# A change to a kernel

A Trainium2 kernel in raw Bass. Each change is traced through the code before it is run; then its result is given, and at the end why.

## The kernel

This version passes the check below. Parts that the changes do not touch are left out, as marked.

~~~python
import math
from contextlib import ExitStack
import concourse.bass as bass
from concourse import mybir
from concourse.alu_op_type import AluOpType as ALU
F32 = mybir.dt.float32
U32 = mybir.dt.uint32
I32 = mybir.dt.int32
ACT = mybir.ActivationFunctionType
AX = mybir.AxisListType.X
P = 128
LN_EPS = 1e-5
TOP_K = 8
# ... lines 14 to 25 left out
ORDER_C = [
    (1, "post", "va3", "dve"), (1, "own", "v10", "act"), (1, "own", "v11", "dve"),
# ... lines 28 to 80 left out
        for _, kind, x, of in self.order:
# ... lines 82 to 85 left out
    def out(self, j, name):
        if isinstance(j, int) and j < 0:
            return 0
        kind = next(k for _, k, x, _ in self.order if x == name)
        return self.before(j + {"pre": -1, "post": 1, "own": 0}[kind], name) + 1
    def run(self, hooks, i, h, par, first=False, last=False):
        for slot, kind, name, _ in self.order:
# ... lines 93 to 100 left out
def walk(eng, n_seq, body):
    body(0, 0, True, False)
    body(1, 1, False, False)
    with eng.Fori(1, n_seq // 2 - 1) as pair:
# ... lines 105 to 108 left out
def bcast(v, n, p=P):
    return v.rearrange("(o n) -> o n", o=1).to_broadcast([p, n])
# ... lines 111 to 114 left out
def experts_shape(t):
    NB, NQ, _ = t["x"].shape
    E = t["L1_ffn_W_up"].shape[0]
    cap = -(-NB * NQ // P) * P + P
    tiles = (TOP_K * NB * NQ + (P - 1) * E) // P
# ... lines 120 to 123 left out
    NB, NQ, D = t["x"].shape
    H = 16
# ... lines 126 to 142 left out
        chosen=sb("chosen", [NQ, E]),
# ... lines 144 to 149 left out
    NB, NQ, D = t["x"].shape
# ... lines 151 to 164 left out
        NB, NQ, D = t["x"].shape
# ... lines 166 to 170 left out
def load_sequence(sp, t, to, j, par, x_free=None, ctx_free=None):
# ... lines 172 to 182 left out
def setup(nc, t, w, bank, first):
    NB, NQ, D = t["x"].shape
    H, CC = 16, D // P
    DK0 = D // H
    E = t["L1_ffn_W_up"].shape[0]
    with ExitStack() as es:
# ... lines 189 to 193 left out
        CAP, _ = experts_shape(t)
# ... lines 195 to 329 left out
def layer0_phase(nc, t, w, bank, arriving, x1pre_d, ctxT_d, rows_d):
    x, ctx = t["x"], t["ctx_512"]
    NB, NQ, D = x.shape
    NK = ctx.shape[1]
    H, CC = 16, D // P
# ... lines 335 to 340 left out
    uses = Lanes(ORDER_A, NB)
# ... lines 342 to 368 left out
    with ExitStack() as es:
# ... lines 370 to 379 left out
        xln, x1ln = sb("xln", [NQ, D]), sb("x1ln", [NQ, D])
# ... lines 381 to 383 left out
        CAP, _ = experts_shape(t)
# ... lines 385 to 399 left out
        lane_full, lane_free = ({lane: sem(f"{lane}_lane_{a}") for lane in lane_bank} for a in ("full", "free"))
        x_stats, x_rstd, x_normed, xres_ready = sem("x_stats"), sem("x_rstd"), sem("x_normed"), sem("xres_ready")
        y_stats, y_rstd, y_normed = sem("y_stats"), sem("y_rstd"), sem("y_normed")
        spare_set, updated, padded, cf_made = sem("spare_set"), sem("updated"), sem("padded"), sem("cf_made")
        def wait_kept(eng, i, n):
            by_dve, by_act = kept(i, n)
            wait(eng, kept_dve, by_dve)
            wait(eng, kept_act, by_act)
        def freed(eng, j, name):
            wait(eng, lane_free[uses.lane[name]], uses.out(j, name))
        with nc.Block() as block:
            @block.sync
            def _(sp):
                def load(j, par):
                    def x_free():
                        wait(sp, x_normed, j - 1)
                        wait(sp, xres_ready, j - 1)
                    load_sequence(sp, t, arriving, j, par, x_free, lambda: freed(sp, j - 2, "ctxT"))
                def store(p):
                    freed(sp, p, "h_in")
                    sp.dma_start(seq(x1pre_d, p), stage[:]).then_inc(stored, 16)
# ... lines 421 to 434 left out
                def body(i, par, first, last):
                    if not (isinstance(i, int) and i + 2 >= NB):
                        load(i + 2, par)
                    if not last:
                        pass_on(i + 1)
                    if not first:
                        store(i - 1)
# ... lines 442 to 446 left out
                store(NB - 1)
# ... lines 448 to 452 left out
            def _(pe):
# ... lines 454 to 473 left out
                def left(mm, name):
                    mm.then_inc(lane_full[uses.lane[name]], 1)
# ... lines 476 to 557 left out
                hooks = {"xT": transposed("xT", xln, x_normed), "ctxT": ctx_transposed, "wo": wo, "lnT": transposed("lnT", x1ln, y_normed),
# ... lines 559 to 596 left out
                mm.then_inc(lane_full["act"], 1)
            def full(eng, lane, n):
                eng.wait_ge(lane_full[lane], n + 1)
                return lane_bank[lane]
            def room_in_pT(eng, i, n):
                wait(eng, lane_full["dve"], uses.out(i - 1, f"va{n // 8}"))
            @block.scalar
            def _(act):
# ... lines 605 to 612 left out
                def keep_turned(i, n):
                    act.wait_ge(turned, H * i + n + 1)
                    room_in_pT(act, i, n)
                    nc.scalar.copy(pT[:, n % PT_RING, :], pt_bank[n % 2][:, :KC * NQ]).then_inc(kept_act, 1)
                def keep_lnT(p, par, n):
                    misc = full(act, "act", n)
                    nc.scalar.copy(flat(x1T[:]), misc[:, :CC * NQ]).then_inc(lane_free["act"], 1)
# ... lines 620 to 625 left out
                def inverse(v):
                    def f(p, par, n):
                        misc = full(act, "act", n)
                        freed(act, p - 1, f"va{v}")
                        nc.scalar.copy(rT[:, v, :], misc[:, :NQ]).then_inc(lane_free["act"], 1)
# ... lines 631 to 640 left out
                def h_into(p, par, n):
                    misc = full(act, "act", n)
                    wait(act, stored, 16 * p)
                    nc.scalar.copy(stage[:, D:2 * D], misc[:NQ, :D]).then_inc(lane_free["act"], 1)
# ... lines 645 to 672 left out
            def _(dve):
# ... lines 674 to 681 left out
                def inverse(i, par, v):
# ... lines 683 to 687 left out
                    nc.vector.tensor_copy(rexp[:, v, :].rearrange("q (h d) -> q h d", d=DK),
                                          rinv[:, heads].unsqueeze(2).to_broadcast([NQ, H // NV, DK])).then_inc(expanded, 1)
# ... lines 690 to 695 left out
                def moments(src, st, j, counted):
                    nc.vector.bn_stats(st[:, 0:6], src).then_inc(counted, 1)
                    wait_apart(dve, counted, 3 * j + 1, spare)
                    nc.vector.bn_aggr(st[:, 6:8], st[:, 0:6]).then_inc(counted, 1)
                    dve.wait_ge(counted, 3 * j + 2)
                    nc.vector.tensor_scalar(st[:, 8:9], st[:, 7:8], LN_EPS, None, ALU.add).then_inc(counted, 1)
# ... lines 702 to 712 left out
                def norm_y(p):
                    norm(stage[:, 0:D], x1ln, stats[:, 1, :], p, y_rstd, y_normed)
# ... lines 715 to 721 left out
                def keep_v(cs):
                    def f(j, par, n):
# ... lines 724 to 726 left out
                        wait(dve, lane_full["dve"], uses.out(j - 2, "va1"))
# ... lines 728 to 742 left out
                def keep_q(j, par, n):
# ... lines 744 to 746 left out
                    for e in range(2):
                        ins = nc.vector.scalar_tensor_tensor(out=qT[par][:, :, e, :], in0=both, scalar=w["half"][:, e:e + 1],
                                                             in1=w["bq0h"][:, e, :].unsqueeze(2).to_broadcast([P, CC, NQ]),
# ... lines 750 to 820 left out
            def _(pool):
                def power(st, j, counted, rstd):
                    pool.wait_ge(counted, 3 * j + 3)
# ... lines 824 to 835 left out
                nc.gpsimd.memset(nowhere[:, D:D + 1], float(NB * NQ * TOP_K)).then_inc(nowhere_made, 1)
# ... lines 837 to 852 left out
def layer1_phase(nc, t, w, bank, x1pre_d, ctxT_d, rows_d, x3_d, wdn, wup, table_d, table, beyond, all_landed, in_wq):
    x, ctx = t["x"], t["ctx_512"]
    NB, NQ, D = x.shape
    NK = ctx.shape[1]
    H, CC = 16, D // P
# ... lines 858 to 865 left out
    uses = Lanes(ORDER_C, NB)
# ... lines 867 to 873 left out
    N_PLACED = 5 + TOP_K
# ... lines 875 to 882 left out
    for one, other in ([("xT", "q0"), ("xT", "q1"), ("va3", "wo"), ("wo", "lnT"), ("lnT", "router"), ("lnT", "shared_up"),
# ... lines 884 to 889 left out
    with ExitStack() as es:
# ... lines 891 to 906 left out
        x1ln = sb("x1ln", [NQ, D])
        xT, x1T = sb("xT", [P, CC, NQ]), sb("x1T", [P, CC, NQ])
        stage, x3 = sb("stage", [NQ, D]), sb("x3", [NQ, D])
# ... lines 910 to 916 left out
        placing, w8 = sb("placing", [NQ, 2 + TOP_K, E]), sb("w8", [NQ, 2 * TOP_K])
        slot_w = sb("slot_w", [NQ, TOP_K])
        ids = es.enter_context(nc.sbuf_tensor("ids", [NQ, TOP_K], U32))
        numbers = es.enter_context(nc.sbuf_tensor("numbers", [NQ, TOP_K], I32))
        rows = sb("rows", [NQ, TOP_K, D + 2])
        rows_last = flat(pT[:])[:NQ, :TOP_K * (D + 2)].rearrange("q (k d) -> q k d", k=TOP_K)
        ids_last, slot_w_last = in_wq([NQ, TOP_K]).bitcast(U32), in_wq([NQ, TOP_K])
        CAP, N = experts_shape(t)
        CH = -(-N // P)
# ... lines 926 to 931 left out
        overlaps = flat(pT[:])[:, TOP_K * (D + 2):TOP_K * (D + 2) + CH * P]
        counted, made, tau_made, spread = sem("counted"), sem("made"), sem("tau_made"), sem("spread")
# ... lines 934 to 939 left out
        lane_full, lane_free = ({lane: sem(f"{lane}_lane_{a}") for lane in lane_bank} for a in ("full", "free"))
        x_stats, x_rstd, x_normed, xres_ready = sem("x_stats"), sem("x_rstd"), sem("x_normed"), sem("xres_ready")
        y_stats, y_rstd, y_normed = sem("y_stats"), sem("y_rstd"), sem("y_normed")
        spare_set, prob_padded = sem("spare_set"), sem("prob_padded")
        h_in_ready, h_ready, x2_ready = sem("h_in_ready"), sem("h_ready"), sem("x2_ready")
        routed, sig_exp, kept_rows = sem("routed"), sem("sig_exp"), sem("kept_rows")
        placed, scattered, shared, shared_exp = sem("placed"), sem("scattered"), sem("shared"), sem("shared_exp")
        wdn_in, numbered, renumbered, weighted = sem("wdn_in"), sem("numbered"), sem("renumbered"), sem("weighted")
        def wait_kept(eng, i, n):
            by_dve, by_act = kept(i, n)
            wait(eng, kept_dve, by_dve)
            wait(eng, kept_act, by_act)
        def freed(eng, j, name):
            wait(eng, lane_free[uses.lane[name]], uses.out(j, name))
        def all_freed(eng, j, *names):
            for of in lane_bank:
                mine = [name for name in names if uses.lane[name] == of]
                if mine:
                    freed(eng, j, later(*mine))
        with nc.Block(no_gpsimd_drain=True) as block:
            @block.sync
            def _(sp):
                def load(j, par):
                    wait(sp, x_normed, j - 1)
                    wait(sp, xres_ready, j - 1)
                    sp.dma_start(xt[par][:], seq(x1pre_d, j)).then_inc(x_in[par], 16)
                    all_freed(sp, j - 2, *(f"k{p}" for p in range(PAIRS)), *(f"v0{c}" for c in range(KC)))
                    all_freed(sp, j - 2, *(f"v1{c}" for c in range(KC)))
                    sp.dma_start(ctxT[par][:], ctxT_d[bass.ds(j, 1)].rearrange("o p k -> (o p) k")).then_inc(ctx_in[par], 16)
                def store(p):
                    freed(sp, p, "shared_down")
                    sp.dma_start(seq(x3_d, p), x3[:]).then_inc(x3_out, 16)
                load(0, 0)
                load(1, 1)
                for e in range(0, E, 8):
                    sp.dma_start(wdn[:, e:e + 8, :], t["L1_ffn_W_down"][e:e + 8].rearrange("e p d -> p e d")).then_inc(wdn_in, 16)
                def body(i, par, first, last):
                    if not (isinstance(i, int) and i + 2 >= NB):
                        load(i + 2, par)
                    if not first and not last:
                        store(i - 1)
                for i in range(NB):
                    body(i, i % 2, i == 0, i == NB - 1)
                def experts_up(group):
                    e = 16 * group
                    for c in range(CC):
                        sp.dma_start(wup[:, e:e + 16, c * P:(c + 1) * P],
# ... lines 987 to 995 stand in the diff
                experts_up(3)
                sp.wait_ge(made, N_TABLE)
                sp.dma_start(table_d.rearrange("(c p) k -> p c k", p=P), tab).then_inc(tab_out, 16)
                sp.wait_ge(tab_out, 16)
                sp.dma_start(table, table_d.rearrange("(o n) k -> o (n k)", o=1)).then_inc(tab_in, 16)
                store(NB - 1)
                sp.wait_ge(wdn_in, 16 * (E // 8))
                sp.wait_ge(x3_out, 16 * NB)
                sp.wait_ge(wup_in, 16 * (E // 16) * CC)
                sp.wait_ge(tab_in, 16)
            @block.tensor
            def _(pe):
                def scores(i, par, g):
                    wait(pe, exped, H * i + 4 * g)
                    all_freed(pe, i, f"q{g // 2}", f"k{2 * g}", f"k{2 * g + 1}")
                    for r in range(4):
                        rows_of = slice(DK * (r % 2), DK * (r % 2) + DK)
                        p = 2 * g + r // 2
                        pe.matmul(s_bank[r][:NQ, :NK], qT[par][rows_of, p, :], kT[par][rows_of, p, :],
                                  start=True, stop=True).then_inc(scored, 1)
                def turn(i, n):
                    wait_kept(pe, i, n - 1)
                    pe.wait_ge(exped, H * i + n + 1)
                    for c in range(KC):
                        mm = pe.transpose(pt_bank[n % 2][:, c * NQ:(c + 1) * NQ],
                                          prob[:, n % RING, c * P:(c + 1) * P], ident[:NQ, :NQ])
                    mm.then_inc(turned, 1)
                def lane(name, n):
                    wait(pe, lane_free[uses.lane[name]], n)
                    return lane_bank[uses.lane[name]]
                def other_lane(name, j, before):
                    if uses.lane[before] != uses.lane[name]:
                        freed(pe, j, before)
                def left(mm, name):
                    mm.then_inc(lane_full[uses.lane[name]], 1)
# ... lines 1031 to 1114 left out
                hooks = {"xT": transposed("xT", xln, x_normed), "wo": wo, "lnT": transposed("lnT", x1ln, y_normed),
# ... lines 1116 to 1122 left out
                pe.wait_ge(prob_padded, 1)
                scores(0, 0, 0)
                def next_scores(i, par, g, last):
                    if g + 1 < NT:
                        scores(i, par, g + 1)
                    elif not last:
                        scores(i + 1, 1 - par, 0)
                def body(i, par, first, last):
                    for g in range(NT):
                        n = 4 * g
                        uses.run(hooks, i, n, par, first, last)
                        next_scores(i, par, g, last)
                        uses.run(hooks, i, n + 1, par, first, last)
                        turn(i, n)
                        turn(i, n + 1)
                        uses.run(hooks, i, n + 2, par, first, last)
                        turn(i, n + 2)
                        turn(i, n + 3)
                        uses.run(hooks, i, n + 3, par, first, last)
                for i in range(NB):
                    body(i, i % 2, i == 0, i == NB - 1)
                def count():
                    pe.wait_ge(exped, H * NB)
                    pe.matmul(bank[0][:, :E], w["ones"][:NQ, :], w["chosen"][:], start=True, stop=False)
                    pe.matmul(bank[0][:, :E], w["ones"][:NQ, :], rt[:, 4, :], start=False, stop=True).then_inc(counted, 1)
                rank_alone = hooks["rank"]
                def rank_and_count(p, par, n):
                    rank_alone(p, par, n)
                    count()
                hooks["rank"] = rank_and_count
                uses.run(hooks, NB, None, 0, last=True)
                for c in range(CH):
                    pe.wait_ge(made, N_MADE - CH + c + 1)
# ... lines 1156 to 1162 stand in the diff
                return lane_bank[lane]
            def valued(eng, i, g):
                wait(eng, lane_full["dve"], uses.out(i, f"va{g}"))
            def room_in_pT(eng, i, n):
                g = n // 4 - PT_RING // 4
                valued(eng, i if g >= 0 else i - 1, g % NT)
            def room_in_vals(eng, j, half):
                valued(eng, j - 1, 2 * half + 1)
            @block.scalar
            def _(act):
                def exponentials(i, par, n):
                    r = n % 4
                    act.wait_ge(maxed, H * i + n + 1)
                    if n == 0:
                        wait(act, inverted, NT * (i - 1))
                    wait(act, turned, H * i + n + 1 - RING)
                    nc.scalar.activation(prob[:, n % RING, :NK], s_bank[r][:NQ, :NK], ACT.Exp, bias=nmax[:, r:r + 1],
                                         accum_out=rsum[:, par, n:n + 1]).then_inc(exped, 1)
                def keep_turned(i, n):
                    act.wait_ge(turned, H * i + n + 1)
                    room_in_pT(act, i, n)
                    nc.scalar.copy(pT[:, n % PT_RING, :], pt_bank[n % 2][:, :KC * NQ]).then_inc(kept_act, 1)
                def q(g):
                    def f(j, par, n):
                        misc = full(act, "act", n)
                        wait(act, scored, H * (j - 1))
                        nc.scalar.activation(flat(qT[par][:, 4 * g:4 * g + 4, :]), misc[:, :4 * NQ], ACT.Copy,
                                             scale=float(DK) ** -0.5).then_inc(lane_free["act"], 1)
                    return f
                def k(p):
                    def f(j, par, n):
                        misc = full(act, "act", n)
                        wait(act, scored, H * (j - 1))
                        nc.scalar.copy(kT[par][:, p, :], misc[:, :NK]).then_inc(lane_free["act"], 1)
                    return f
                def v(half, c):
                    def f(j, par, n):
                        misc = full(act, "act", n)
                        room_in_vals(act, j, half)
                        nc.scalar.copy(vals[:KEYS[c][1], c, half * HALF:(half + 1) * HALF], misc[:KEYS[c][1], :HALF]).then_inc(lane_free["act"], 1)
                    return f
                def inverse(g):
                    def f(p, par, n):
                        misc = full(act, "act", n)
                        freed(act, p if g >= 2 else p - 1, f"va{(g - 2) % NT}")
                        nc.scalar.copy(rT[:, g % 2, :], misc[:, :2 * NQ]).then_inc(lane_free["act"], 1)
# ... lines 1209 to 1216 left out
                def shared_exps(p, par, n):
                    misc = full(act, "act", n)
                    wait(act, shared, 3 * p)
                    nc.scalar.copy(z[:], misc[:, :NQ]).then_inc(lane_free["act"], 1)
                    act.wait_ge(lane_free["act"], n + 1)
                    nc.scalar.activation(sig[:, 0, :], z[:], ACT.Exp, scale=-1.0).then_inc(shared_exp, 1)
                hooks = {f"q{g}": q(g) for g in range(2)} | {f"k{p}": k(p) for p in range(PAIRS) if uses.lane[f"k{p}"] == "act"}
                hooks |= {f"v{half}{c}": v(half, c) for half in range(2) for c in range(KC) if uses.lane[f"v{half}{c}"] == "act"} | {f"r{g}": inverse(g) for g in range(NT)}
                hooks |= {"router": lambda p, par, n: sigmoid_exp(p), "shared_up": shared_exps}
                tanh_h(0)
                uses.run(hooks, -1, None, 1, first=True)
                for n in range(4):
                    exponentials(0, 0, n)
                def next_exponentials(i, par, n, last):
                    if n + 4 < H:
                        exponentials(i, par, n + 4)
                    elif not last:
                        exponentials(i + 1, 1 - par, n + 4 - H)
                def tanhs(i, n, last):
                    if n == 0 and not last:
                        tanh_h(i + 1)
                def body(i, par, first, last):
                    for g in range(NT):
                        n = 4 * g
                        tanhs(i, n, last)
                        uses.run(hooks, i, n, par, first, last)
                        next_exponentials(i, par, n, last)
                        tanhs(i, n + 1, last)
                        uses.run(hooks, i, n + 1, par, first, last)
                        keep_turned(i, n)
                        keep_turned(i, n + 1)
                        next_exponentials(i, par, n + 1, last)
                        tanhs(i, n + 2, last)
                        uses.run(hooks, i, n + 2, par, first, last)
                        next_exponentials(i, par, n + 2, last)
                        next_exponentials(i, par, n + 3, last)
                        tanhs(i, n + 3, last)
                        uses.run(hooks, i, n + 3, par, first, last)
                        keep_turned(i, n + 2)
# ... lines 1256 to 1261 stand in the diff
                def maximum(i, n):
                    r = n % 4
                    dve.wait_ge(scored, H * i + n + 1)
                    nc.vector.tensor_reduce(nmax[:, r:r + 1], s_bank[r][:NQ, :NK], AX, ALU.max, negate=True).then_inc(maxed, 1)
                def keep_turned(i, n):
                    dve.wait_ge(turned, H * i + n + 1)
                    room_in_pT(dve, i, n)
                    nc.vector.tensor_copy(pT[:, n % PT_RING, :], pt_bank[n % 2][:, :KC * NQ]).then_inc(kept_dve, 1)
                def inverse(i, par, g):
                    heads = slice(4 * g, 4 * g + 4)
                    dve.wait_ge(exped, H * i + 4 * g + 4)
                    nc.vector.reciprocal(rinv[:, heads], rsum[:, par, heads]).then_inc(inverted, 1)
                    dve.wait_ge(inverted, NT * i + g + 1)
                    freed(dve, i if g >= 2 else i - 1, f"r{(g - 2) % NT}")
                    nc.vector.tensor_copy(rexp[:, g % 2, :].rearrange("q (h d) -> q h d", d=DK),
                                          rinv[:, heads].unsqueeze(2).to_broadcast([NQ, 4, DK])).then_inc(expanded, 1)
                def normalise(g):
                    def f(i, par, n):
                        misc = full(dve, "dve", n)
                        freed(dve, i, f"r{g}")
                        nc.vector.tensor_tensor(flat(oT[par][:, 2 * g:2 * g + 2, :]), misc[:, :2 * NQ], rT[:, g % 2, :],
                                                ALU.mult).then_inc(lane_free["dve"], 1)
                    return f
                def moments(src, st, j, counted):
                    nc.vector.bn_stats(st[:, 0:6], src).then_inc(counted, 1)
                    wait_apart(dve, counted, 3 * j + 1, spare)
                    nc.vector.bn_aggr(st[:, 6:8], st[:, 0:6]).then_inc(counted, 1)
                    dve.wait_ge(counted, 3 * j + 2)
                    nc.vector.tensor_scalar(st[:, 8:9], st[:, 7:8], LN_EPS, None, ALU.add).then_inc(counted, 1)
                def norm(src, dst, st, j, rstd, done):
                    dve.wait_ge(rstd, j + 1)
                    nc.vector.tensor_scalar(dst[:], src, st[:, 6:7], st[:, 9:10], ALU.subtract, ALU.mult).then_inc(done, 1)
                def h_sum(j, par):
# ... lines 1295 to 1309 left out
                def norm_y(p):
                    wait(dve, kept_rows, p)
                    norm(stage[:], x1ln, stats[:, 1, :], p, y_rstd, y_normed)
# ... lines 1313 to 1353 left out
                def choose(p):
                    step = counter(routed, N_ROUTER, p, 2)
                    step(nc.vector.max(rts[:, 0:TOP_K], rt[:, 2, :]))
                    step(nc.vector.match_replace(rt[:, 3, :], rts[:, 0:TOP_K], rt[:, 2, :], GONE))
# ... lines 1358 to 1370 left out
                def place_in(p, par, n):
# ... lines 1372 to 1376 left out
                    step(nc.vector.max(w8[:, 0:TOP_K], placing[:, 1, :]), False)
                def pick(p, ks):
                    for k in ks:
                        nc.vector.scalar_tensor_tensor(out=placing[:, 2 + k, :], in0=placing[:, 1, :], scalar=w8[:, k:k + 1], in1=rt[:, 6, :],
                                                       op0=ALU.is_equal, op1=ALU.mult,
                                                       accum_out=w8[:, TOP_K + k:TOP_K + k + 1]).then_inc(placed, 1)
                def place_end(p):
                    nc.vector.tensor_tensor(w["chosen"][:], w["chosen"][:], rt[:, 4, :], ALU.add).then_inc(placed, 1)
                    if p < NB - 1:
                        wait(dve, scattered, 16 * TOP_K * p)
                    nc.vector.tensor_scalar(ids[:] if p < NB - 1 else ids_last, w8[:, 0:TOP_K], -1.0, None, ALU.add).then_inc(placed, 1)
                    dve.wait_ge(placed, N_PLACED * p + N_PLACED - 1)
                    nc.vector.tensor_scalar(slot_w[:] if p < NB - 1 else slot_w_last, w8[:, TOP_K:], g_tanh[:NQ, 3:4], None, ALU.mult).then_inc(placed, 1)
# ... lines 1390 to 1397 left out
                def keep_x3(p, par, n):
                    misc = full(dve, "dve", n)
                    wait(dve, x3_out, 16 * p)
                    nc.vector.scalar_tensor_tensor(out=x3[:], in0=misc[:NQ, :D], scalar=g_tanh[:NQ, 3:4],
# ... lines 1402 to 1408 left out
                parts_y = [(2, moments_y), (4, norm_y), (9, choose), (11, sigmoids), (12, weigh), (9, shared_silu),
                           (15, lambda p: pick(p, range(0, 2))), (14, lambda p: pick(p, range(2, 6))),
                           (13, lambda p: pick(p, range(6, 8))), (15, place_end)]
# ... lines 1412 to 1463 left out
                def tile_counts():
                    dve.wait_ge(counted, 1)
                    dve.wait_ge(tau_made, 1)
                    step(nc.vector.memset(final[:, E:], float(E * CAP)))
                    step(nc.vector.tensor_copy(tau, tau_i))
                    step(nc.vector.tensor_scalar(tiles_i[:, 0, :], bank[0][:, :E], float(P - 1), None, ALU.add))
                    step(nc.vector.tensor_scalar(final[:, :E], bank[0][:, :E], -float(P), 0.0, ALU.add, ALU.max))
                    step(nc.vector.scalar_tensor_tensor(out=final[:, :E], in0=final[:, :E], scalar=-1.0, in1=w["region"][:], op0=ALU.add, op1=ALU.add))
                def tile_table():
                    step(nc.vector.tensor_scalar(tiles_i[:, 1, :], tiles_i[:, 0, :], P.bit_length() - 1, None, ALU.arith_shift_right))
                    step(nc.vector.tensor_copy(tiles, tiles_i[:, 1, :]))
                    step(nc.vector.tensor_tensor_scan(upto, w["ones"][:, :E], tiles, 0.0, ALU.mult, ALU.add))
                    step(nc.vector.tensor_scalar(ahead, tiles, -float(P), float(CAP), ALU.mult, ALU.add))
                    step(nc.vector.tensor_tensor(more, final[:, 1:], final[:, :E], ALU.subtract))
                    for c in range(CH):
                        for to, of in enumerate((w["ones"][:, :E], ahead, more)):
                            step(nc.vector.scalar_tensor_tensor(out=picked, in0=upto, scalar=tau[:, c:c + 1], in1=of,
                                                                op0=ALU.is_le, op1=ALU.mult, accum_out=found[:, to, c:c + 1]))
                    step(nc.vector.tensor_scalar(tab[:, :, 0], found[:, 0, :], float(E - 1), None, ALU.min))
                    step(nc.vector.scalar_tensor_tensor(out=found[:, 3, :], in0=tau, scalar=float(P), in1=found[:, 1, :], op0=ALU.mult, op1=ALU.add))
                    step(nc.vector.scalar_tensor_tensor(out=found[:, 2, :], in0=found[:, 2, :], scalar=final[:, 0:1], in1=found[:, 3, :],
                                                        op0=ALU.add, op1=ALU.min))
                    step(nc.vector.tensor_copy(tab[:, :, 1], found[:, 2, :]))
                    assert done[0] == N_TABLE
                def overlapped():
                    step(nc.vector.tensor_scalar(all_landed, upto[0:1, E - 1:E], float(RESULTS), None, ALU.add))
                    step(nc.vector.tensor_tensor(found[:, 3, :], found[:, 3, :], found[:, 2, :], ALU.subtract))
                    for c in range(CH):
                        step(nc.vector.tensor_scalar(overlaps[:, c * P:(c + 1) * P], ident[:], found[:, 3, c:c + 1], None, ALU.mult))
                    assert done[0] == N_MADE
                    dve.wait_ge(spread, 1)
                    nc.vector.tensor_scalar(beyond, bank[1][:, :CH * P], tau[:, 0:1], float(NOWHERE), ALU.is_gt, ALU.mult)
                done = [0]
                post("va3")
                post("wo")
                moments_y(p)
                norm_y(p)
                post("lnT")
                post("router")
                choose(p)
# ... lines 1504 to 1512 stand in the diff
                overlapped()
            @block.gpsimd
            def _(pool):
                def power(st, j, counted, rstd):
                    pool.wait_ge(counted, 3 * j + 3)
                    nc.gpsimd.tensor_tensor(st[:, 9:10], st[:, 8:9], w["neg_half"][:NQ, :], ALU.pow).then_inc(rstd, 1)
                def residual_x(j, par):
                    pool.wait_ge(x2_ready, j + 1)
                    freed(pool, j - 2, "wo")
                    nc.gpsimd.tensor_tensor(xres[par][:], xt[par][:, 0:D], w["tgbo"][1][:NQ, :], ALU.add).then_inc(xres_ready, 1)
                def fill(p):
                    pool.wait_ge(y_normed, p + 1)
                    wait(pool, scattered, 16 * TOP_K * p)
                    nc.gpsimd.tensor_copy(rows[:, :, 0:D], x1ln[:].unsqueeze(1).to_broadcast([NQ, TOP_K, D])).then_inc(kept_rows, 1)
                    if not (isinstance(p, int) and p == 0):
                        nc.gpsimd.tensor_scalar(rows[:, :, D], rows[:, :, D], float(NQ * TOP_K), None, ALU.add).then_inc(renumbered, 1)
                def weighted_rows(p):
                    if not (isinstance(p, int) and p == 0):
                        pool.wait_ge(renumbered, p)
                    pool.wait_ge(kept_rows, p + 1)
                    pool.wait_ge(placed, N_PLACED * (p + 1))
                    nc.gpsimd.tensor_copy(rows[:, :, D + 1], slot_w[:]).then_inc(weighted, 1)
                    pool.wait_ge(weighted, p + 1)
                def spaced(p, k):
                    pool.wait_ge(exped, H * (p + 2) + 6 + 5 * k // 4)
                def scatter(p, ks, apart=True):
                    for k in ks:
                        if apart:
                            spaced(p, k)
                        nc.gpsimd.indirect_dma_start(rows_d, bass.IndirectOffsetOnAxis(ap=ids[:, k:k + 1], axis=0),
                                                     rows[:, k, :], None).then_inc(scattered, 16)
                def before(j, par):
                    power(stats[:, 0, :], j, x_stats, x_rstd)
                    residual_x(j, par)
                def after(p):
                    power(stats[:, 1, :], p, y_stats, y_rstd)
                    if not (isinstance(p, int) and p == 0):
                        weighted_rows(p - 1)
                        scatter(p - 1, range(TOP_K))
                    fill(p)
                nc.gpsimd.iota(numbers[:], pattern=[[1, TOP_K]], base=0, channel_multiplier=TOP_K).then_inc(numbered, 1)
                pool.wait_ge(numbered, 1)
                nc.gpsimd.tensor_copy(rows[:, :, D], numbers[:]).then_inc(numbered, 1)
                pool.wait_ge(numbered, 2)
                before(0, 0)
                def body(i, par, first, last):
                    if not last:
                        before(i + 1, 1 - par)
                    if not first:
                        after(i - 1)
                for i in range(NB):
                    body(i, i % 2, i == 0, i == NB - 1)
                p = NB - 1
                nc.gpsimd.iota(tau_i, pattern=[[P, CH]], base=0, channel_multiplier=1).then_inc(tau_made, 1)
                weighted_rows(p - 1)
# ... lines 1568 to 1580 stand in the diff
                for k in range(TOP_K):
                    nc.gpsimd.indirect_dma_start(rows_d, bass.IndirectOffsetOnAxis(ap=ids_last[:, k:k + 1], axis=0),
                                                 rows_last[:, k, :], None).then_inc(scattered, 16)
                pool.wait_ge(scattered, 16 * TOP_K * NB)
def expert_phase(nc, t, w, bank, rows_d, results_d, x3_d, out, table, beyond, all_landed, wup, wdn):
    NB, NQ, D = t["x"].shape
    E = t["L1_ffn_W_up"].shape[0]
    CAP, N = experts_shape(t)
    RB = 8
    TURN = 16
    RES = RESULTS
    DEST = 16
    HID, STAGE, DOWN = 4, 4, 4
    CC = D // P
    with ExitStack() as es:
        def sem(name):
            return es.enter_context(nc.semaphore(name))
        def sb(name, shape):
            return es.enter_context(nc.sbuf_tensor(name, shape, F32))
        LATE = N - TURN + 2
        xr = sb("xr", [P, RB, D + 2])
        in_wo, in_wk, in_wv = pieces(w["wo1"]), pieces(w["wk1"]), pieces(w["wv1"])
        staged_w = [w["tgbo"][0][:], w["tgbo"][1][:], w["cf"][:], in_wo([P, D])]
        xrT = [flat(w["sup"][:]), w["sdn"][:]]
        hidT = in_wo([P, HID, P])
        LATE_IN_WO = 4
        xr_late = [in_wo([P, D + 2]) for _ in range(LATE_IN_WO)]
        xr_late += [sb(f"xr_late{n}", [P, D + 2])[:] for n in range(N - LATE - LATE_IN_WO)]
        res = [of([P, D]) for of in (in_wk, in_wv) for _ in range(RES // 2)]
        x_in = [sem(f"rows_in{b}") for b in range(RB)]
        late_in = [sem(f"late_rows_in{b}") for b in range(N - LATE)]
        res_out = [sem(f"results_out{b}") for b in range(RES)]
        x_turned, xT_out, upped, silued = sem("x_turned"), sem("xT_out"), sem("upped"), sem("silued")
# ... lines 1614 to 1616 left out
        OWN = NB * NQ // P
        RUN, GAP = 4 * D, 8
        GROUP = RUN // D
        assert OWN * P == NB * NQ and OWN % GROUP == 0 and TOP_K * D == 2 * RUN
        in_wup, in_wdn = pieces(wup), pieces(wdn)
        EACH = E * D // (2 * (RUN + GAP))
        got = [of([P, 2, RUN + GAP]) for of in (in_wup, in_wdn) for _ in range(EACH)]
        GOT = len(got)
        x3 = sb("x3_in", [P, OWN // GROUP, RUN + GAP])
        x3_here, written = sem("x3_here"), sem("written")
# ... lines 1627 to 1634 left out
        def pe_sums(n):
            return sum(on_pe(m) for m in range(n))
        def summed_by(n):
            return (piled, pe_sums(n + 1)) if on_pe(n) else (added, dve_sums(n + 1))
        results = results_d.rearrange("(p t h k) d -> p t h (k d)", p=P, t=OWN, h=2)
        groups = "b q d -> (b q d)"
        x3_rows = x3_d.rearrange(groups).rearrange("(p g r) -> p g r", p=P, r=RUN)
        out_rows = out.rearrange(groups).rearrange("(p g r) -> p g r", p=P, r=RUN)
        def tiles(body):
            def f(eng):
                for b in range(TURN):
                    body(b, b)
                with eng.Fori(1, N // TURN - 1) as m:
                    for b in range(TURN):
                        body(m * TURN + b, b)
                for b in range(TURN):
                    body(N - TURN + b, b)
            return f
        def inside(n):
            return not isinstance(n, int) or 0 <= n < N
        def late(n):
            return isinstance(n, int) and n >= LATE
        def rows_of(n, b):
            return xr_late[n - LATE] if late(n) else xr[:, b % RB, :]
        def passes(n, b, ring):
            return (n - b % ring) * (16 // ring)
        def from_table(engine, n, column, most):
            return nc.values_load(table[0:1, bass.ds(n * 2 + column, 1)], engines=(engine,), min_val=0, max_val=most,
                                  skip_runtime_bounds_check_because="the table is made with a minimum against this bound")
        with nc.Block() as block:
            @block.sync
            def _(sp):
                def load(n, b):
# ... lines 1668 to 1686 stand in the diff
                    if n >= GOT:
                        by, done = summed_by(n - GOT)
                        sp.wait_ge(by, done)
                    sp.dma_start(got[n % GOT][:, :, :RUN], results[:, n]).then_inc(arrived[n % GOT], 16)
            @block.gpsimd
            def _(pool):
                for n in range(N):
                    pool.wait_ge(res_made, n + 1)
                    nc.gpsimd.indirect_dma_start(results_d, bass.IndirectOffsetOnAxis(ap=dest[:, n % DEST:n % DEST + 1], axis=0),
                                                 res[n % RES], None, bounds_check=results_d.shape[0] - 1,
                                                 oob_is_err=False).then_inc(res_out[n % RES], 16)
                for b in range(RES):
                    pool.wait_ge(res_out[b], 16 * (N // RES))
                for b in range(RES):
                    nc.gpsimd.memset(nothing[:, b:b + 1], 0.0).then_inc(res_made, 1)
            @block.tensor
            def _(pe):
                def turn_rows(n, b):
                    if late(n):
                        pe.wait_ge(late_in[n - LATE], 16)
                    else:
                        pe.wait_ge(x_in[b], passes(n, b, RB) + 16)
                    for c in range(CC):
                        mm = pe.transpose(bank[b % 2][:, c * P:(c + 1) * P], rows_of(n, b)[:, c * P:(c + 1) * P], ident[:])
                    mm.then_inc(x_turned, 1)
                def up(n, b):
                    pe.wait_ge(xT_out, n + 1)
                    pe.wait_ge(w_staged, n + 1)
                    for c in range(CC):
                        mm = pe.matmul(bank[2 + b % 2][:, :P], staged_w[b % STAGE][:, c * P:(c + 1) * P],
                                       xrT[b % 2][:, c * P:(c + 1) * P], start=(c == 0), stop=(c == CC - 1))
                    mm.then_inc(upped, 1)
                def down(n, b, e):
# ... lines 1720 to 1723 left out
                def round(base):
# ... lines 1725 to 1729 left out
                    for b in range(TURN):
# ... lines 1731 to 1745 left out
                with nc.tensor.Fori(1, N // TURN - 1) as m:
                    round(m * TURN)
                round(N - TURN)
                down(N - 1, (N - 1) % RB, from_table(mybir.EngineType.PE, N - 1, 0, E - 1))
                pe.wait_ge(xT_out, N)
                pe.wait_ge(x3_here, 16 * (OWN // GROUP))
                for n in range(OWN):
# ... lines 1753 to 1757 left out
                    pe.matmul(to, ident[:], x3[:, n // GROUP, n % GROUP * D:(n % GROUP + 1) * D], start=True, stop=False)
                    for h in range(2):
                        for k in range(GROUP):
                            mm = pe.matmul(to, ident[:], one[:, h, k * D:(k + 1) * D], start=False, stop=(h == 1 and k == GROUP - 1))
                    mm.then_inc(piled, 1)
            @block.vector
            def _(dve):
# ... lines 1765 to 1774 left out
                dve.wait_ge(x3_here, 16 * (OWN // GROUP))
                for n in range(OWN):
# ... lines 1777 to 1780 left out
                    nc.vector.tensor_tensor(one[:, 0, :RUN], one[:, 0, :RUN], one[:, 1, :RUN], ALU.add).then_inc(summed, 1)
                    dve.wait_ge(summed, mine + 1)
                    nc.vector.tensor_tensor(one[:, 0, :2 * D], one[:, 0, :2 * D], one[:, 0, 2 * D:RUN], ALU.add).then_inc(summed, 1)
                    dve.wait_ge(summed, mine + 2)
                    nc.vector.tensor_tensor(one[:, 0, :D], one[:, 0, :D], one[:, 0, D:2 * D], ALU.add).then_inc(summed, 1)
                    to = x3[:, n // GROUP, n % GROUP * D:(n % GROUP + 1) * D]
# ... lines 1787 to 1789 left out
            def _(act):
                def stage_weights(n, b):
                    wait(act, upped, n + 1 - STAGE)
                    e = from_table(mybir.EngineType.Activation, n, 0, E - 1)
                    nc.scalar.copy(staged_w[b % STAGE], wup[:, bass.ds(e, 1), :].rearrange("p o d -> p (o d)")).then_inc(w_staged, 1)
# ... lines 1795 to 1812 left out
                keep_result(N - 1, RB - 1)
                half = GROUP // 2
                def keep_sums(first, end):
                    for n in range(first, end):
                        if on_pe(n):
                            act.wait_ge(piled, pe_sums(n + 1))
                            nc.scalar.copy(x3[:, n // GROUP, n % GROUP * D:(n % GROUP + 1) * D],
# ... lines 1820 to 1822 left out
                for g in range(OWN // GROUP):
                    if g < OWN // GROUP - 1:
                        keep_sums(g * GROUP, (g + 1) * GROUP)
                        act.dma_start(out_rows[:, g], x3[:, g, :RUN]).then_inc(written, 16)
                    else:
                        for a in range(2):
                            keep_sums(g * GROUP + a * half, g * GROUP + (a + 1) * half)
                            act.dma_start(out_rows[:, g, a * half * D:(a + 1) * half * D],
                                          x3[:, g, a * half * D:(a + 1) * half * D]).then_inc(written, 16)
                act.wait_ge(written, 16 * (OWN // GROUP + 1))
def build_kernel(nc, t, out):
    NB, NQ, D = t["x"].shape
    E = t["L1_ffn_W_up"].shape[0]
    CAP, N = experts_shape(t)
    x1pre_d = nc.dram_tensor("x1_and_h_in", [NB, NQ, 2 * D], F32).ap()
    ctxT_d = nc.dram_tensor("context_turned", [NB, t["ctx_512"].shape[2], t["ctx_512"].shape[1]], F32).ap()
    x3_d = nc.dram_tensor("x3", [NB, NQ, D], F32).ap()
    rows_d = nc.dram_tensor("expert_rows", [E * CAP + P, D + 2], F32).ap()
    results_d = nc.dram_tensor("expert_results", [NB * NQ * TOP_K, D], F32).ap()
    table_d = nc.dram_tensor("tile_table", [-(-N // P) * P, 2], I32).ap()
# ... lines 1843 to 1881 left out
~~~

## The check

Each version is built for the chip and then run in the instruction-level simulator with its race detector on. The run must end, and the outputs must be finite and agree with the reference within bounds. A version can fail by a data race, a semaphore race, a deadlock, NaN or inf, wrong values, a read of memory that it has not written, or a refusal by the build. The simulator fills memory that was never written with NaN and refuses most reads of bytes that still belong to an earlier tile. The race detector takes semaphore waits and drains, with what follows from them, as order. Queue order serves between TensorE's matmuls and transposes, except in the row-tile case below; on another engine it does not order a compute instruction's write after an earlier compute instruction's read, whatever the distance. It also counts as data races, when nothing orders them, two engines on one PSUM bank and 32-partition quadrant, reads included; two matmuls from different row tiles of one tiling mode into one bank and quadrant; and two Pool instructions in which different Q7 cores both read or both write the same 16 partitions, the cores being counted from each operand's start partition. A wait on an engine's compute instruction covers its earlier compute instructions. Most reads of SBUF or PSUM bytes last written under another tensor's name are refused, padding included.

## Change 1, to the kernel above

~~~diff
--- before.py
+++ after.py
@@ -987,9 +987,9 @@
                                      t["L1_ffn_W_up"][e:e + 16, c * P:(c + 1) * P, :].rearrange("e p f -> p e f")).then_inc(wup_in, 16)
                 sp.wait_ge(scored, H * (NB - 1))
                 experts_up(0)
-                store(NB - 2)
                 sp.wait_ge(scored, H * NB)
                 experts_up(1)
+                store(NB - 2)
                 sp.wait_ge(turned, H * NB)
                 experts_up(2)
                 sp.wait_ge(lane_full["dve"], uses.out(NB - 1, "va3"))
@@ -1156,7 +1156,7 @@
                     mm = pe.matmul(bank[1][:, c * P:(c + 1) * P], w["ones"][:], overlaps[:, c * P:(c + 1) * P], start=True, stop=True)
                 mm.then_inc(spread, 1)
                 pe.wait_ge(weighted, NB)
-                for _ in range(70):
+                for _ in range(24):
                     pe.transpose(bank[0][:, :P], ident[:], ident[:])
             def full(eng, lane, n):
                 eng.wait_ge(lane_full[lane], n + 1)
@@ -1256,6 +1256,10 @@
                         keep_turned(i, n + 3)
                 for i in range(NB):
                     body(i, i % 2, i == 0, i == NB - 1)
+                act.wait_ge(y_normed, NB)
+                wait_kept(act, NB - 1, H)
+                act.wait_ge(lane_full["dve"], uses.out(NB - 1, "va3"))
+                nc.scalar.copy(rows_last[:, :, 0:D], x1ln[:].unsqueeze(1).to_broadcast([NQ, TOP_K, D])).then_inc(kept_rows, 1)
                 uses.run(hooks, NB, None, 0, last=True)
             @block.vector
             def _(dve):
@@ -1504,9 +1508,10 @@
                 sigmoids(p)
                 weigh(p)
                 post("rank")
+                pick(p, range(TOP_K))
+                dve.wait_ge(counted, 1)
+                place_end(p)
                 tile_counts()
-                pick(p, range(TOP_K))
-                place_end(p)
                 tile_table()
                 shared_silu(p)
                 post("shared_down")
@@ -1568,13 +1573,9 @@
                 scatter(p - 1, range(TOP_K // 2), apart=False)
                 power(stats[:, 1, :], p, y_stats, y_rstd)
                 scatter(p - 1, range(TOP_K // 2, TOP_K), apart=False)
-                wait_kept(pool, p, H)
-                pool.wait_ge(lane_full["dve"], uses.out(p, "va3"))
-                pool.wait_ge(y_normed, p + 1)
-                nc.gpsimd.tensor_copy(rows_last[:, :, 0:D], x1ln[:].unsqueeze(1).to_broadcast([NQ, TOP_K, D])).then_inc(kept_rows, 1)
+                pool.wait_ge(kept_rows, p + 1)
                 nc.gpsimd.tensor_scalar(rows_last[:, :, D], rows[:, :, D], float(NQ * TOP_K), None, ALU.add).then_inc(renumbered, 1)
                 pool.wait_ge(renumbered, p)
-                pool.wait_ge(kept_rows, p + 1)
                 pool.wait_ge(placed, N_PLACED * (p + 1))
                 nc.gpsimd.tensor_copy(rows_last[:, :, D + 1], slot_w_last).then_inc(weighted, 1)
                 pool.wait_ge(weighted, p + 1)
@@ -1668,19 +1669,17 @@
                     wait(sp, res_made, n - RB + 1)
                     row = from_table(mybir.EngineType.SP, n, 1, E * CAP)
                     sp.dma_start(xr[:, b % RB, :], rows_d[bass.ds(row, P), :]).then_inc(x_in[b % RB], 16)
-                for b in range(TURN):
-                    load(b, b)
-                    g = b - (TURN - OWN // GROUP)
-                    if g >= 0:
-                        sp.dma_start(x3[:, g, :RUN], x3_rows[:, g]).then_inc(x3_here, 16)
-                for n in range(LATE, N):
+                def load_late(n):
                     row = from_table(mybir.EngineType.SP, n, 1, E * CAP)
                     sp.dma_start(xr_late[n - LATE], rows_d[bass.ds(row, P), :]).then_inc(late_in[n - LATE], 16)
-                with nc.sync.Fori(1, N // TURN - 1) as m:
-                    for b in range(TURN):
-                        load(m * TURN + b, b)
-                for n in range(N - TURN, LATE):
+                for n in range(LATE):
                     load(n, n % TURN)
+                    if n % TURN == TURN - 1:
+                        g = n // TURN
+                        if g < N - LATE:
+                            load_late(LATE + g)
+                        if g % 2 == 0 and g // 2 < OWN // GROUP:
+                            sp.dma_start(x3[:, g // 2, :RUN], x3_rows[:, g // 2]).then_inc(x3_here, 16)
                 landed = sp.value_load(all_landed[0:1, 0:1], min_val=TOP_K * NB * NQ // P + RES, max_val=N + RES)
                 sp.wait_ge(res_made, landed)
                 for n in range(OWN):
~~~

### Trace

1. Hunks in order.
   - 1a, SP tail of layer 1: `store(NB - 2)` moves behind `wait_ge(scored, H * NB)` and `experts_up(1)`. Touches x3, x3_d, x3_out.
   - 1b, PE: 24 filler transposes into `bank[0]` instead of 70.
   - 1c, ACT: three sets of waits and a copy of x1ln into `rows_last[:, :, 0:D]` (bytes of pT), incrementing kept_rows, ahead of ACT's tail hooks.
   - 1d, DVE: `pick` and `place_end` run before `tile_counts`, with `wait_ge(counted, 1)` between them. Touches w8, placing, rt, `w["chosen"]`, ids_last, slot_w_last, placed.
   - 1e, Pool: its copy and three sets of waits go, and `wait_ge(kept_rows, p + 1)` moves up.
   - 1f, SP of the expert phase: the loads are unrolled to `range(LATE)`, with late loads spread one per turn and x3 loads one per two turns.

2. 1a. In the body, `if not first and not last: store(i - 1)` stores 0..NB-3. The tail stores NB-2 and then NB-1, so order and count stay. `keep_x3` of NB-1 waits x3_out at 16*(NB-1), which needs the moved store. That store sits behind scored = H*NB, reached in the last body iteration of PE. `keep_x3` of NB-2 needs only store NB-3, issued without that gate. No cycle appears.

3. 1b. The fillers follow `wait_ge(weighted, NB)` and the `made` waits. DVE's reads of `bank[0]` in tile_counts precede the last CH increments of made, which PE awaits. The final DVE read is of `bank[1]`. A smaller count alters nothing but time.

4. 1c, bytes. rows_last is `pT[:NQ, :TOP_K*(D+2)]`. The earlier writer is keep_turned on ACT; `wait_kept(act, NB - 1, H)` waits for it. Earlier readers are PE's va matmuls; lane_full["dve"] up to va3 of NB-1 covers them, since matmuls complete in order. x1ln is awaited by y_normed = NB. `overlaps` starts at TOP_K*(D+2), beyond the copy. The copy is fp32 SBUF to SBUF with a broadcast source, legal on ScalarE.

5. 1c, cycle? y_normed = NB needs DVE's post("va3"), post("wo"), moments_y, norm_y, and Pool's power. Does any need ACT's tail? normalise waits `freed(dve, i, "r3")`, and r3 is emptied by ACT. If r3 were a "post" entry, ACT would sit ahead of it for ever. Its ORDER_C entry is left out. The visible first entry is va3 at slot 1, and r3 needs exped of its own sequence, available before the body ends. Nothing printed shows a cycle. Router and shared_up on ACT come after lnT.

6. 1c and 1e, kept_rows. fill runs for 0..NB-2, giving NB-1 increments from Pool, then ACT's gives NB. Could ACT's increment meet an earlier wait? DVE waits kept_rows at NB-1 before norm_y(NB-1), and ACT waits for the y_normed that follows it. Pool's `weighted_rows(p - 1)` wait at NB-1 precedes its power(NB-1), on which norm_y depends. Both old waits are behind, so the increments are ordered.

7. 1e, removed waits. Pool wrote columns D and D+1 of rows_last under the pT waits. Now kept_rows = NB implies ACT passed the same waits. `renumbered` counts NB-2 from fill plus 1, equal to p = NB-1. These columns do not overlap ACT's columns 0:D.

8. 1d, WAR on chosen. PE's count reads `w["chosen"]` and rt[:, 4]. place_end writes chosen, after `dve.wait_ge(counted, 1)`. pick before that wait writes only placing[:, 2+k] and w8, which count does not read. That part holds. place_end's wait on placed at N_PLACED*p + 12 covers the eight picks and ids_last.

9. 1d, what precedes pick? The last line of place_in is `step(nc.vector.max(w8[:, 0:TOP_K], placing[:, 1, :]), False)`. The two steps printed in choose are written without the argument: `step(max(rts...))` is followed directly by a match_replace that reads rts, so an ordinary step waits for its own completion. The max itself reads placing[:, 1], which the prior step made, so False cannot be dropping a wait in front of it. It reads as dropping the wait behind it. The counter body is left out.

10. Is that missing wait made up? Before: place_in, then tile_counts with two waits on others and five `step` calls, each waiting on made; a wait on a later DVE instruction covers the max. Only then came pick. In the steady body, picks run at slots 13 to 15.
    After: `post("rank")`, then `pick(p, range(TOP_K))`. The first pick, k = 0, is scalar_tensor_tensor with `scalar=w8[:, 0:1]`, and pick contains no wait. The added `wait_ge(counted, 1)` comes after all eight picks, and counted comes from PE anyway.

11. Does queue order serve for this read-after-write? The Trainium skill, on VectorE's drain, says it does not: a [P,1] result used as the very next op's scalar operand was read stale in every element when no semaphore stood between. In the kernel, moments also puts a wait or a spare between bn_stats and bn_aggr. So writer max and reader pick, adjacent on w8[:, 0:1], are unordered: a data race on SBUF. Only an unseen wait inside `post` could close it.

12. 1f. N and OWN are not printed. experts_up(3) with 16 per group suggests E = 64. TURN = 16, so N - LATE = 14 late tiles; one per full turn below LATE needs N/16 - 1 >= 14, N >= 240. With OWN = 32, N is about 320: g runs 0..18, all 14 late loads go out by g = 13, and x3 loads at even g to 14 give 8 = OWN/GROUP. With half of that OWN there would be too few. The shape is not shown, so no finding rests here.
    Slots: for n = 0, 8, 304, `load(n, n % 16)` uses b % 8 = 0 and x_in[0], as before. res_made waits at n-7 are unchanged, and late tiles use their own semaphores.

13. Weighing: the stores, the ACT copy, kept_rows and chosen are closed by quoted waits. The r3 entry and the value of N stay unseen. The strongest fault is max into w8 followed at once by pick reading it as a scalar, present on every schedule because both are adjacent in one queue. The forecast is a data race in layer 1's tail, with doubt over the unseen `step` and `post`.

Verdict before the run: it fails with a data race (chance of passing: 33 in 100).

### Result

The version passed the check. It also gave the right result on a Trainium2 chip.

## Why change 1 passed

A near version failed with a data race:

~~~text
RaceCondition: Single-core race (core 0)
WRITE(chosen) without proper synchronization with prior op READ(chosen) which is PE instruction #10644, but this WRITE is only synchronized with PE instructions through #10643.
Prior Instruction I-24824 :  PE Matmult wait:S[exped_1]>=512 out=[dt.float32@bank0_set:[[512, 128], [1, 64]]] in=[dt.float32@chosen_set:[[64, 112], [1, 64]], dt.float32@ones_set:[[128, 112], [1, 128]]] start_tensor_calc=True stop_tensor_calc=False tile_size=(128, 128) tile_position=(0, 0) 
[cut]
~~~

From that version to this one:

~~~diff
--- before.py
+++ after.py
@@ -1510,4 +1510,5 @@
                 post("rank")
                 pick(p, range(TOP_K))
+                dve.wait_ge(counted, 1)
                 place_end(p)
                 tile_counts()
~~~

Moving `place_end` ahead of `tile_counts` takes it out from behind a wait that it needs. `place_end` opens by writing `w["chosen"]`, which PE's `count()` reads in its first matmul. In the old order, `tile_counts` and its `dve.wait_ge(counted, 1)` came first.

The near version had no such wait before the write. Its message names WRITE(chosen) against PE instruction #10644, synchronised only through #10643. The printed operands (`ones` and `chosen`, out in `bank0`, wait exped >= 512) match that first matmul.

The added `dve.wait_ge(counted, 1)` closes this. `counted` is incremented on the second matmul of `count()`. The check states that a wait on an engine's compute instruction covers its earlier compute instructions, and the skill page on TensorE says matmuls complete in program order. `rt[:, 4, :]` is only read by `place_end`, and the picks write only `placing` and `w8`, so they may stand before the wait.

ACT's new copy is guarded by `wait_kept(act, NB - 1, H)`, the `lane_full["dve"]` wait and `y_normed`. Pool follows through `pool.wait_ge(kept_rows, p + 1)`.

The simulator and the chip run both passed. The near version was not run on a chip; if its write landed before the first matmul read `chosen`, the last sequence's choices would be counted twice.

The trace in hindsight. Steps 9 to 11 went wrong. Step 9 took the `False` in `step(nc.vector.max(w8[:, 0:TOP_K], placing[:, 1, :]), False)` to mean that no order exists before `pick`, although no printed line defines it. Step 11 then called the race present and left only `post` as a possible closer. The body of `step` was equally open, so the printed lines supported a question, not a finding. The pass shows that the pair is ordered; which line does so is not shown. The stale-scalar rule cited from the skill page is right, but its premise of no wait was assumed. Step 13 and the verdict repeat the error: adjacency in the queue was assumed, so "present on every schedule" had no support. Step 10 likewise took the `step` calls of `tile_counts` to wait on `made`, which no printed line shows.

Step 8 had already reached the real risk and closed it correctly.

Step 12 guessed OWN = 32 and a load at n = 304. The message's 512 gives NB = 32 from `H * NB`, and its operands give NQ = 112 and E = 64. So OWN = 28, and the printed `tiles` expression gives 287. If N is rounded up to 288 for TURN (likely), LATE is 274 with 17 full turns. That issues all 14 late loads and the 7 x3 loads.

To carry over. When a write is moved ahead of a block on the same engine, list the waits inside that block and check that each one guarding the write against another engine's read now stands before it. An undefined flag on a helper is an open question, not evidence of a missing wait.
